# A change to a kernel

A Trainium2 kernel in raw Bass. Each change is traced through the code before it is run; then its result is given, and at the end why.

## The inputs

From the reference program:

~~~python
kernel_name = 'mk_decoder_preln_d1_seqx_r8_14d6cb'
~~~

The reference program's inputs, by name, type and shape:

~~~text
x: float32 [8, 128, 256]
ctx_2048: float32 [8, 128, 256]
L0_attn_W_dq: float32 [256, 128]
L0_attn_W_uq: float32 [128, 224]
L0_attn_W_qr: float32 [128, 32]
L0_attn_W_dkv: float32 [256, 170]
L0_attn_W_ukv: float32 [170, 480]
L0_attn_W_kr: float32 [256, 32]
L0_attn_W_o: float32 [256, 256]
L0_attn_q_ln_w: float32 [128]
L0_attn_q_ln_b: float32 [128]
L0_attn_kv_ln_w: float32 [170]
L0_attn_kv_ln_b: float32 [170]
L0_xattn_Wh: float32 [2, 128, 128]
L0_xattn_wg_w: float32 [256, 256]
L0_xattn_wo_w: float32 [256, 256]
L0_xattn_gn_gamma: float32 [256]
L0_xattn_gn_beta: float32 [256]
L0_ffn_gate_w: float32 [16, 256]
L0_ffn_w_gate_up: float32 [16, 256, 352]
L0_ffn_w_down: float32 [16, 176, 256]
L0_ffn_shared_gate_up: float32 [256, 704]
L0_ffn_shared_down: float32 [352, 256]
~~~

## The kernel

This version passes the check below. Parts that the changes do not touch are left out, as marked.

~~~python
import numpy as np
import concourse.bass as bass
from concourse import mybir
from contextlib import ExitStack
T = 128
B = 8
D = 256
KD = D // 128
H, DH = 16, 16
HN = 14
NOPE = HN * DH
ROPE = (H - HN) * DH
# ... lines 13 to 17 left out
CH = 4
NC = H // CH
HD = 128
XH = D // HD
E = 16
I = 176
# ... lines 24 to 33 left out
C_ID, C_ROPE, C_HEAD, C_DECAY = 0, 128, 128 + 4 * DH, 128 + 4 * DH + 8
C_IOTA = C_DECAY + XH * T
# ... lines 36 to 38 left out
def constants():
# ... lines 40 to 47 left out
    for h in range(XH):
        expo = (p[None, :] - p[:, None]).astype(np.float64)
        decay = np.where(expo <= 0, (1.0 - 2.0 ** (-5.0 - h)) ** expo, 0.0)
        decay = decay / np.sqrt(decay.sum(-1))[None, :] / np.sqrt(float(HD))
        c[:, C_DECAY + h * T:C_DECAY + (h + 1) * T] = decay.T
    c[:, C_IOTA:C_IOTA + E] = np.arange(E)
    return c
def routing_constants():
    c = np.zeros((128, R_N), np.float32)
    p = np.arange(128)[:, None]
    c[:, R_THR:R_THR + B] = 128.0 * np.arange(B)
    c[:, R_LOW:R_LOW + E * E] = (np.arange(E)[None, :] < np.arange(E)[:, None]).reshape(1, -1)
    c[:, R_BLK:R_BLK + BLOCKS] = np.arange(BLOCKS)
    c[:, R_SLOT:R_SLOT + T] = np.arange(T)
    c[:, R_TOK:R_TOK + B] = T * np.arange(B)
    c[:, R_TOK + B:R_TOK + 2 * B] = p + 1
    c[:, R_DUMMY:R_DUMMY + BLOCKS] = DUMMY + T * np.arange(BLOCKS) + p + 1
    return c
def bf16_constants():
# ... lines 67 to 73 stand in the diff
    ctx = ExitStack()
    with ctx:
        def sb(name, shape, dt=f32):
            return ctx.enter_context(nc.sbuf_tensor(name, shape, dt))
        def sem(name):
            return ctx.enter_context(nc.semaphore(name))
        ffn_in = nc.dram_tensor("ffn_in", [B * T, D], f32).ap()
        expert_out = nc.dram_tensor("expert_out", [DUMMY + BLOCKS * T, D], f32).ap()
        tab = sb("tab", [128, C_N])
        wm_s = sb("wm_s", [128, KD, MW])
        idf = tab[:, C_ID:C_ID + 128]
        tabr = wm_s[:].rearrange("p k n -> p (k n)")[:, 0:R_N]
        tabb = sb("tabb", [128, 2 * 128], bf16)
        maskb, trib = (tabb[:, i * 128:(i + 1) * 128] for i in range(2))
        onesb = sb("onesb", [128, 128], bf16)
# ... lines 89 to 94 left out
        wh_s = sb("wh_s", [128, XH, HD])
# ... lines 96 to 104 left out
        qx_s = sb("qx_s", [128, B, 4, T])
        ck_s = sb("ck_s", [128, XH, B, T])
        cv_s = sb("cv_s", [128, B, XH, HD])
        kbd = sb("kbd", [128, 2, 2, 8, T])
        xh = sb("xh", [128, 2, D])
        xT = sb("xT", [128, 2, KD, T])
        lat = sb("lat", [128, 2, QP + KP])
        cqT = sb("cqT", [128, 2, T])
        ckvT = sb("ckvT", [KPH, 2, 2, T])
        qk = sb("qk", [128, 2, 2 * D])
        rope_t = sb("rope_t", [128, 2, 2, 2 * ROPE])
        v_s = sb("v_s", [128, 3, H, DH + 1])
        qkT = sb("qkT", [128, 2, 4, T])
        mx = sb("mx", [128, 2, CH])
        sc_s = sb("sc_s", [128, 2, CH, T])
        pr_s = sb("pr_s", [128, 2, CH, T])
        prT = sb("prT", [128, 2, CH, T])
        rden = sb("rden", [128, 2, H])
        o_s = sb("o_s", [128, 2, D])
# ... lines 124 to 131 stand in the diff
        rs = sb("rs", [128, 2, 2, 1])
        agp = sb("agp", [128, 2, 2, 2, 2])
        vep = sb("vep", [128, 2, 2, 2])
        rsp = sb("rsp", [128, 2, 2, 2])
        ag2 = sb("ag2", [128, 2, 2, 2])
        ve2 = sb("ve2", [128, 2, 2])
        rs2 = sb("rs2", [128, 2, 2])
        LX, LX1 = range(2)
        MIX, FFN = range(2)
        bank = [ctx.enter_context(nc.psum_tensor(f"bank{i}", [128, 512], f32)) for i in range(8)]
# ... lines 142 to 169 stand in the diff
         pool_gated, pe_cross_out, dve_x2_var, pool_x2_rstd, dve_ffn_in, pe_ffn_in_T, act_ffn_in_T,
         pe_logits) = [sem(n) for n in (
            "dve_decayed pe_mix dve_mix_var pool_mix_rstd dve_mix_normed pe_mix_T act_mix_T pool_gated "
            "pe_cross_out dve_x2_var pool_x2_rstd dve_ffn_in pe_ffn_in_T act_ffn_in_T pe_logits").split()]
        act_x2, pe_shared_up = sem("act_x2"), sem("pe_shared_up")
        (dve_logits, act_router_exp, dve_top2, pe_counts, dve_block_experts) = [sem(n) for n in (
            "dve_logits act_router_exp dve_top2 pe_counts dve_block_experts").split()]
        dve_slot_hot, pe_slot_table, dve_rows, dma_ffn_in = [sem(n) for n in "dve_slot_hot pe_slot_table dve_rows dma_ffn_in".split()]
        (pe_shared_gate, act_shared_silu, dve_shared_hidden, pe_shared_T, act_shared_T, pe_shared_down,
         dve_shared_added) = [sem(n) for n in (
            "pe_shared_gate act_shared_silu dve_shared_hidden pe_shared_T act_shared_T pe_shared_down "
            "dve_shared_added").split()]
        dma_gathered = [sem(f"dma_gathered{i}") for i in range(RB)]
        dma_scattered = [sem(f"dma_scattered{i}") for i in range(RB)]
        (pe_block_T, dve_block_T, pe_expert_up, act_expert_silu, dve_hidden, pe_hidden_T, act_hidden_T,
         pe_expert_down, dve_expert_out) = [sem(n) for n in (
            "pe_block_T dve_block_T pe_expert_up act_expert_silu dve_hidden pe_hidden_T act_hidden_T "
            "pe_expert_down dve_expert_out").split()]
        dma_token_outputs = [sem(f"dma_token_outputs{i}") for i in range(B)]
        dve_first_sum, dve_second_sum, dma_out = sem("dve_first_sum"), sem("dve_second_sum"), sem("dma_out")
# ... lines 190 to 194 left out
        prr = [pr_s[:].rearrange("p r h t -> p (r h t)"), 0]
# ... lines 196 to 198 left out
        aT = carve(scr, XH * T).rearrange("p (h t) -> p h t", h=XH)
        atmp = carve(scr, XH * T).rearrange("p (h t) -> p h t", h=XH)
        yh = [xh, xb]
        yT = [xT, bxT]
# ... lines 203 to 206 left out
        xfT = ck_s
# ... lines 208 to 229 left out
        qxr = [qx_s[:].rearrange("p b k t -> p (b k t)"), 0]
        hot = carve(qxr, B * T).bitcast(bf16).rearrange("p (n t) -> p n t", n=2 * B)
        num = carve(qxr, 2 * B * BLOCKS).rearrange("p (n b) -> p n b", n=2 * B)
        num_b = carve(qxr, 2 * B * BLOCKS).bitcast(bf16).rearrange("p (f n b) -> p f n b", f=2, n=2 * B)
        bx = carve(qxr, RB * D).rearrange("p (r n) -> p r n", r=RB)
        yg = [half.rearrange("p (r k d) -> p r k d", r=B // 2, k=2) for half in
              (cv_s[:].rearrange("p b h e -> p (b h e)"), gu_s[:].rearrange("p k e n -> p (k e n)")[:, 0:B * D])]
        yg = [yg[t // (B // 2)][:, t % (B // 2)] for t in range(B)]
        bs = carve(prr, 2 * I).rearrange("p (r n) -> p r n", r=2)
        bh = carve(prr, 2 * I).rearrange("p (r n) -> p r n", r=2)
        bhT = carve(ptr, 4 * T)[0:IH, :].rearrange("p (r k t) -> p r k t", r=2, k=2)
        idx = ptr[0][:, ptr[1]:].bitcast(i32)[:, 0:2 * BLOCKS].rearrange("p (k b) -> p k b", k=2)
        ids = ptr[0][:, ptr[1] + 64:ptr[1] + 64 + 4 * BLOCKS].rearrange("p (k b) -> p k b", k=4)
        def xpart(b):
            return [i for i, (lo, hi) in enumerate(XPARTS) if lo <= b < hi][0]
        block = ctx.enter_context(nc.Block())
# ... lines 246 to 256 stand in the diff
            sp.dma_start(wq_s[:], w_q).then_inc(ld_w_q, 16)
            sp.dma_start(tabb[:], table_b).then_inc(ld_table_b, 16)
            sp.dma_start(wkv_s[:], w_kv.rearrange("(k p) n -> p k n", p=KPH)).then_inc(ld_w_kv, 16)
# ... lines 260 to 266 stand in the diff
            sp.dma_start(gn_s[:], gn.rearrange("(k p) n -> p k n", p=128)).then_inc(ld_wg_wo, 16)
            sp.dma_start(gate_s[:], gate.rearrange("(k p) n -> p k n", p=128)).then_inc(ld_gate, 16)
            sp.dma_start(sgu_s[:], s_gu_d.rearrange("(k p) n -> p k n", p=128)).then_inc(ld_shared, 16)
            for k in range(KD):
                for e in range(0, E, 4):
                    sp.dma_start(gu_s[:, k, e:e + 4, :],
                                 w_gu[e:e + 4, k * 128:(k + 1) * 128, :].rearrange("e p n -> p e n")).then_inc(ld_gate_up, 16)
            for k in range(2):
                for e in range(0, E, 8):
                    sp.dma_start(dn_s[:, k, e:e + 8, :],
                                 w_dn[e:e + 8, k * IH:(k + 1) * IH, :].rearrange("e p n -> p e n")).then_inc(ld_down, 16)
            sp.wait_ge(pe_latents, B)
            sp.dma_start(tabr, table_r).then_inc(ld_table_r, 16)
            sp.wait_ge(pe_scores, NC * B)
            sp.dma_start(sdn_s[:, 0:2, :], s_dn_d[0:256, :].rearrange("(k p) n -> p k n", p=128)).then_inc(ld_shared, 16)
            sp.dma_start(sdn_s[0:SI - 256, 2, :], s_dn_d[256:SI, :]).then_inc(ld_shared, 16)
            for q in range(PAIRS):
                sp.wait_ge(dve_ffn_in, q + 1)
                sp.dma_start(ffn_in[2 * q * T:2 * (q + 1) * T, :].rearrange("(b p) d -> p b d", b=2),
                             x1_s[:, 2 * q:2 * q + 2, :]).then_inc(dma_ffn_in, 16)
            for r in range(RB):
                sp.wait_ge(dma_scattered[r], 16 * len(range(r, BLOCKS, RB)))
            for t in range(B):
                sp.dma_start(yg[t],
                             expert_out[0:SLOTS, :].rearrange("(k b p) d -> b p k d", k=2, b=B)[t]).then_inc(dma_token_outputs[t], 16)
            sp.wait_ge(dma_out, 16 * B)
        @block.gpsimd
        def _(pool):
# ... lines 295 to 304 left out
            def expand(b, g):
                pool.wait_ge(act_qk_T, b + 1)
                if b >= 2:
                    pool.wait_ge(pe_scores, NC * (b - 2) + 2 * (g + 1))
# ... lines 309 to 313 left out
            pool.wait_ge(ld_table, 16)
            tiles = lambda b: 0 <= b < B
            for i in range(-2, B + 2):
                if tiles(i - 2):
                    rsqrt(LX1, i - 2, dve_x1_var, pool_x1_rstd)
                if tiles(i + 2):
                    rsqrt_latent(i + 2)
                if tiles(i + 1):
# ... lines 322 to 324 left out
                if tiles(i + 1):
# ... lines 326 to 329 left out
            def gate_mix(q):
# ... lines 331 to 334 left out
                nc.gpsimd.tensor_tensor(zT[q % 2][:], qx_s[:, 2 * q:2 * q + 2, 0:KD, :].rearrange("p b k t -> p k b t"),
# ... lines 336 to 356 left out
            pool.wait_ge(dma_ffn_in, 16 * PAIRS)
            pool.wait_ge(dve_rows, 1)
            for i in range(BLOCKS + LAG):
                if i < BLOCKS:
                    if i >= RB:
                        pool.wait_ge(pe_block_T, i - RB + 1)
                    pool.indirect_dma_start(bx[:, i % RB, :], None, ffn_in[:],
                                            bass.IndirectOffsetOnAxis(ap=idx[:, 0, i:i + 1], axis=0)).then_inc(dma_gathered[i % RB], 16)
                k = i - LAG
                if k >= 0:
                    pool.wait_ge(dve_expert_out, k + 1)
                    pool.indirect_dma_start(expert_out[:], bass.IndirectOffsetOnAxis(ap=idx[:, 1, k:k + 1], axis=0),
                                            by[:, k % RB, :], None).then_inc(dma_scattered[k % RB], 16)
        @block.tensor
        def _(pe):
# ... lines 372 to 379 stand in the diff
            def front_project(b):
                pe.wait_ge(act_x_T, b + 1)
                if b >= 1:
                    pe.wait_ge(dve_queries, b)
                for k in range(KD):
                    last = mm(bank[4][:, 0:MW], xT[:, b % 2, k, :], wm_s[:, k, :], start=k == 0, stop=k == KD - 1)
                last.then_inc(pe_latents, 1)
            def latent_transpose(b):
                pe.wait_ge(dve_latents_normed, b + 1)
                tr(bank[4][:, 0:T], lat[:, b % 2, 0:QP], idf)
                for k in range(2):
                    last = tr(bank[4][0:KPH, (k + 1) * T:(k + 2) * T],
                              lat[:, b % 2, QP + k * KPH:QP + (k + 1) * KPH], idf)
                last.then_inc(pe_latents_T, 1)
            def keys_values(b):
                pe.wait_ge(act_latents, b + 1)
                if b >= 3:
                    pe.wait_ge(act_attn_T, b - 2)
                for k in range(2):
                    last = mm(bank[3][:, 0:NOPE + D], ckvT[:, b % 2, k, :], wkv_s[:, k, :], start=k == 0, stop=k == 1)
                last.then_inc(pe_keys_values, 1)
                mm(bank[4][:, 0:QW], cqT[:, b % 2, :], wq_s[:], start=True, stop=True).then_inc(pe_queries, 1)
            def qk_transpose(b):
                pe.wait_ge(dve_queries, b + 1)
                pe.wait_ge(act_keys_values, b + 1)
                pe.wait_ge(act_x_T, min(b + 2, B))
                for k in range(4):
                    last = tr(bank[5][:, k * T:(k + 1) * T], qk[:, b % 2, k * 128:(k + 1) * 128], idf)
                last.then_inc(pe_qk_T, 1)
            def scores(n):
                b, c = n // NC, n % NC
                g = c // 2
                if c == 0:
                    pe.wait_ge(act_qk_T, b + 1)
                if c % 2 == 0:
                    pe.wait_ge(pool_keys_spread, 2 * b + g + 1)
                if n >= 2:
                    pe.wait_ge(dve_masked, n - 1)
                h0 = (c % 2) * CH
                o = bank[n % 2][:].rearrange("p (h k) -> p h k", h=CH)
                mm(o, qkT[:, b % 2, g, :], kbd[:, b % 2, g, h0:h0 + CH, :], start=True, stop=True).then_inc(pe_scores, 1)
            def prob_transpose(n):
                pe.wait_ge(act_exp, n + 1)
                if n >= 1:
                    pe.wait_ge(act_probs_T, n)
                for h in range(CH):
                    last = tr(bank[2][:, h * T:(h + 1) * T], pr_s[:, n % 2, h, :], idf)
                last.then_inc(pe_probs_T, 1)
            def weigh_values(n):
                b, c = n // NC, n % NC
                pe.wait_ge(act_probs_T, n + 1)
                if c == 0 and b >= 1:
                    pe.wait_ge(dve_attn_normed, b)
                for h in range(CH):
                    hh = c * CH + h
                    last = mm(bank[6][:, hh * (DH + 1):(hh + 1) * (DH + 1)], prT[:, n % 2, h, :],
                              v_s[:, b % 3, hh, :], start=True, stop=True)
                last.then_inc(pe_weighed, 1)
            def out_bank(b):
                return bank[3] if b < B - 1 else bank[0]
            def out_transpose(b):
                pe.wait_ge(dve_attn_normed, b + 1)
                if 1 <= b < B - 1:
                    pe.wait_ge(act_x1_T, b)
                if b == B - 1:
                    pe.wait_ge(dve_masked, NC * B)
                for k in range(KD):
                    last = tr(out_bank(b)[:, k * T:(k + 1) * T], o_s[:, b % 2, k * 128:(k + 1) * 128], idf)
                last.then_inc(pe_attn_T, 1)
            def out_project(b):
                pe.wait_ge(act_attn_T, b + 1)
                pe.wait_ge(act_keys_values, min(b + 4, B))
                for k in range(KD):
                    last = mm(out_bank(b)[:, 0:D], oT[:, b % 2, k, :], wout_s[:, k, :], start=k == 0, stop=k == KD - 1)
                last.then_inc(pe_attn_out, 1)
            def cross_transpose(b):
                pe.wait_ge(dve_x1_normed, b + 1)
# ... lines 457 to 504 stand in the diff
                if m == KD - 1:
                    last.then_inc(pe_gates, 1)
            def cross_residual(q):
                if q == 0:
                    pe.wait_ge(act_x1_T, B - 1)
                if q >= 2:
                    pe.wait_ge(act_x2, q - 1)
                mm(bank[cross_bank[q % 2]][:], idf, x1_s[:, 2 * q:2 * q + 2, :].rearrange("p b d -> p (b d)"),
                   start=True, stop=False, skip_group_check=True)
            tiles = lambda b: 0 <= b < B
            def attention(n):
                if 0 <= n < NC * B:
                    scores(n)
                if 0 <= n - 2 < NC * B:
                    prob_transpose(n - 2)
                if 0 <= n - 3 < NC * B:
                    weigh_values(n - 3)
            pe.wait_ge(ld_identity, 16)
# ... lines 523 to 542 stand in the diff
                if i == 2:
                    pe.wait_ge(ld_w_out, 16)
                    pe.wait_ge(ld_wg_wo, 48)
                attention(NC * i)
                if tiles(i + 1):
                    keys_values(i + 1)
                if tiles(i + 2):
                    front_transpose(i + 2)
                if i == 0:
                    pe.wait_ge(act_ctx_values, 4)
                attention(NC * i + 1)
                if tiles(i - 2):
                    out_project(i - 2)
                if tiles(i + 2):
                    front_project(i + 2)
                attention(NC * i + 2)
                if tiles(i + 1):
# ... lines 560 to 567 stand in the diff
                if i == B - 2:
                    gates(0, 1)
                if i == B - 1:
                    gates(1, 0)
                if tiles(i - 1):
                    out_transpose(i - 1)
# ... lines 574 to 597 stand in the diff
                o = bank[mix_bank[q]][:].rearrange("p (b h e) -> p b h e", b=2, h=XH)
                for h in range(XH):
                    last = mm(o[:, :, h, :], aT[:, h, :], cv_s[:, 2 * q:2 * q + 2, h, :],
                              start=h == 0, stop=h == XH - 1, skip_group_check=True)
                last.then_inc(pe_mix, 1)
            def mix_transpose(q):
                pe.wait_ge(dve_mix_normed, q + 1)
                pe.wait_ge(act_mix_T, q) if q else pe.wait_ge(act_gates, 3)
                for b in range(2):
                    for k in range(KD):
                        last = tr(bank[2][:, (2 * k + b) * T:(2 * k + b + 1) * T],
                                  yh[q % 2][:, b, k * 128:(k + 1) * 128], idf)
                last.then_inc(pe_mix_T, 1)
            def cross_out(q):
                pe.wait_ge(pool_gated, q + 1)
                for b in range(2):
                    for k in range(KD):
                        last = mm(bank[cross_bank[q % 2]][:, b * D:(b + 1) * D], zT[q % 2][:, k, b, :], wo_s[:, k, :],
                                  start=False, stop=b == 1 and k == KD - 1, skip_group_check=True)
                last.then_inc(pe_cross_out, 1)
            def ffn_transpose(q):
# ... lines 619 to 621 left out
                for b in range(2):
                    for k in range(KD):
                        last = tr(bank[4][:, (2 * k + b) * T:(2 * k + b + 1) * T],
                                  x1_s[:, 2 * q + b, k * 128:(k + 1) * 128], idf)
                last.then_inc(pe_ffn_in_T, 1)
            def router(q):
                pe.wait_ge(act_ffn_in_T, q + 1)
                for b in (2 * q, 2 * q + 1):
                    for k in range(KD):
                        last = mm(bank[5][:, b * E:(b + 1) * E], xfT[:, k, b, :], gate_s[:, k, :],
                                  start=k == 0, stop=k == KD - 1)
                last.then_inc(pe_logits, 1)
            def shared_gate(b):
                pe.wait_ge(act_ffn_in_T, b // 2 + 1)
                pe.wait_ge(dve_shared_hidden, b - 1) if b >= 2 else pe.wait_ge(act_x2, (b + 1) * PAIRS // 2)
                for k in range(KD):
                    last = mm(bank[shared_bank[b % 2][0]][:, 0:SI], xfT[:, k, b, :], sgu_s[:, k, 0:SI],
                              start=k == 0, stop=k == KD - 1)
                last.then_inc(pe_shared_gate, 1)
            def shared_up(b):
                for k in range(KD):
                    last = mm(bank[shared_bank[b % 2][1]][:, 0:SI], xfT[:, k, b, :], sgu_s[:, k, SI:2 * SI],
                              start=k == 0, stop=k == KD - 1)
                last.then_inc(pe_shared_up, 1)
            def shared_transpose(b):
                pe.wait_ge(dve_shared_hidden, b + 1)
                pe.wait_ge(act_shared_T, b) if b else pe.wait_ge(act_ffn_in_T, PAIRS)
                for k in range(3):
                    r = min(128, SI - k * 128)
                    last = tr(bank[4][0:r, k * T:(k + 1) * T], sh[:, b % 2, k * 128:k * 128 + r], idf)
                last.then_inc(pe_shared_T, 1)
            def shared_down(b):
# ... lines 654 to 656 left out
                for k in range(3):
                    r = min(128, SI - k * 128)
                    last = mm(bank[0][:, 0:D], shT[0:r, b % 2, k, :], sdn_s[0:r, k, :], start=k == 0, stop=k == 2)
                last.then_inc(pe_shared_down, 1)
            def count_pairs():
# ... lines 662 to 664 left out
                for t in range(B - 1):
                    mm(rank[:, (t + 1) * E:].rearrange("p (t e) -> p t e", e=E), onesb[:],
                       mb[:, t:t + 1, :].to_broadcast([128, B - 1 - t, E]), start=t == 0, stop=False,
                       skip_group_check=True)
                mm(rank, trib, mb[:].rearrange("p t e -> p (t e)"), start=False, stop=True, skip_group_check=True)
                for t in range(B):
                    last = mm(bank[2][:, B * E:(B + 1) * E], onesb[:], mb[:, t, :], start=t == 0, stop=t == B - 1)
                last.then_inc(pe_counts, 1)
            def slot_table():
                pe.wait_ge(dve_slot_hot, 1)
                pe.wait_ge(pool_block_numbers, 1)
                for k in range(2):
                    for t in range(B):
                        for f in range(2):
                            last = mm(bank[5][:, k * BLOCKS:(k + 1) * BLOCKS], hot[:, k * B + t, :],
                                      num_b[:, f, k * B + t, :], start=t == 0 and f == 0, stop=t == B - 1 and f == 1)
                last.then_inc(pe_slot_table, 1)
            def block_transpose(slot, nth, i):
# ... lines 683 to 685 left out
                for k in range(KD):
                    last = tr(bank[6 + slot % 2][:, k * T:(k + 1) * T], bx[:, slot, k * 128:(k + 1) * 128], idf)
                last.then_inc(pe_block_T, 1)
            def hidden_transpose(i, par):
# ... lines 690 to 692 left out
                for k in range(2):
                    last = tr(bank[1][0:IH, k * T:(k + 1) * T], bh[:, par, k * IH:(k + 1) * IH], idf)
                last.then_inc(pe_hidden_T, 1)
            def expert_up(i, par, e):
# ... lines 697 to 699 left out
                for k in range(KD):
                    last = mm(bank[2 + par][:, 0:2 * I], bxT[:, par, k, :], gu_s[:, k, bass.ds(e, 1), :],
                              start=k == 0, stop=k == KD - 1)
                last.then_inc(pe_expert_up, 1)
            def expert_down(i, par, e):
                pe.wait_ge(act_hidden_T, i + 1)
                for k in range(2):
                    last = mm(bank[4 + par][:, 0:D], bhT[:, par, k, :], dn_s[:, k, bass.ds(e, 1), :],
# ... lines 708 to 714 left out
            def step(i, j, nth):
# ... lines 716 to 721 left out
            pe.wait_ge(ld_gate, 16)
# ... lines 723 to 774 left out
            with pe.Fori(0, FULL) as nth:
                for j in range(RB):
                    step(nth * RB + (j + 2), j, nth)
            for i in range(RB * FULL + 2, BLOCKS - 1):
                step(i, i - 2 - RB * FULL, FULL)
# ... lines 780 to 798 left out
        def _(act):
            copy = lambda o, i: nc.scalar.activation(o, i, ACT.Copy)
            def exps(n):
# ... lines 802 to 804 left out
                for h in range(CH):
                    last = nc.scalar.activation(pr_s[:, n % 2, h, :], sc_s[:, n % 2, h, :], ACT.Exp,
                                                bias=mx[:, n % 2, h:h + 1])
                last.then_inc(act_exp, 1)
            def kv_out(b):
# ... lines 810 to 812 left out
                if b >= 3:
                    act.wait_ge(pe_weighed, NC * (b - 2))
                copy(qk[:, b % 2, D:D + NOPE], bank[3][:, 0:NOPE])
                copy(v_s[:, b % 3, :, 0:DH], bank[3][:, NOPE:NOPE + D].rearrange("p (h d) -> p h d", h=H)).then_inc(act_keys_values, 1)
            def ot_out(b):
                act.wait_ge(pe_attn_T, b + 1)
                if b >= 2:
                    act.wait_ge(pe_attn_out, b - 1)
                copy(oT[:, b % 2, :, :].rearrange("p k t -> p (k t)"), bank[3 if b < B - 1 else 0][:, 0:D]).then_inc(act_attn_T, 1)
            def xT_out(b):
                act.wait_ge(pe_x_T, b + 1)
                if b >= 2:
                    act.wait_ge(pe_latents, b - 1)
                copy(xT[:, b % 2, :, :].rearrange("p k t -> p (k t)"), bank[5][:, 0:D]).then_inc(act_x_T, 1)
            def qkT_out(b):
                act.wait_ge(pe_qk_T, b + 1)
                if b >= 2:
                    act.wait_ge(pe_scores, NC * (b - 1))
                    act.wait_ge(pool_keys_spread, 2 * (b - 1))
                copy(qkT[:, b % 2, :, :].rearrange("p k t -> p (k t)"), bank[5][:, 0:4 * T]).then_inc(act_qk_T, 1)
            def prT_out(n):
                act.wait_ge(pe_probs_T, n + 1)
                if n >= 2:
                    act.wait_ge(pe_weighed, n - 1)
                copy(prT[:, n % 2, :, :].rearrange("p k t -> p (k t)"), bank[2][:]).then_inc(act_probs_T, 1)
            def x1T_out(b):
# ... lines 839 to 851 stand in the diff
                act.wait_ge(pe_latents_T, b + 1)
                if b >= 2:
                    act.wait_ge(pe_queries, b - 1)
                nc.scalar.activation(cqT[:, b % 2, :], bank[4][:, 0:T], ACT.Identity, scale=lnq_s[:, 0:1], bias=lnq_s[:, 1:2])
                for k in range(2):
# ... lines 857 to 878 stand in the diff
                    prT_out(n - 2)
# ... lines 880 to 897 stand in the diff
                    kv_out(i + 1)
                if tiles(i + 2):
                    xT_out(i + 2)
                attention(NC * i + 1)
                attention(NC * i + 2)
                if tiles(i + 1):
                    qkT_out(i + 1)
                if tiles(i - 2):
                    x1T_out(i - 2)
                if i >= 0:
                    prT_out(NC * i + 1)
                if tiles(i - 1):
                    ot_out(i - 1)
                if tiles(i + 2):
                    latents_out(i + 2)
# ... lines 913 to 929 stand in the diff
                if q >= 2:
                    act.wait_ge(pool_gated, q - 1)
                for k in range(KD):
                    last = nc.scalar.activation(yT[q % 2][:, k, :, :].rearrange("p b t -> p (b t)"),
                                                bank[2][:, 2 * k * T:2 * (k + 1) * T],
                                                ACT.Identity, scale=gn_s[:, k, 0:1], bias=gn_s[:, k, 1:2])
                last.then_inc(act_mix_T, 1)
            def xfT_out(q):
                act.wait_ge(pe_ffn_in_T, q + 1)
                copy(xfT[:, :, 2 * q:2 * q + 2, :], bank[4][:].rearrange("p (k b t) -> p k b t", k=KD, b=2)).then_inc(act_ffn_in_T, 1)
            def x2_out(q):
                act.wait_ge(pe_cross_out, q + 1)
                copy(x_s[:, 2 * q:2 * q + 2, :].rearrange("p b d -> p (b d)"), bank[cross_bank[q % 2]][:]).then_inc(act_x2, 1)
            def shared_silu(b):
                act.wait_ge(pe_shared_gate, b + 1)
# ... lines 945 to 947 left out
            def shT_out(b):
# ... lines 949 to 951 left out
                copy(shT[:, b % 2, 0:2, :].rearrange("p k t -> p (k t)"), bank[4][:, 0:2 * T])
                copy(shT[0:SI - 256, b % 2, 2, :], bank[4][0:SI - 256, 2 * T:3 * T]).then_inc(act_shared_T, 1)
# ... lines 954 to 980 left out
            def hT_out(i, par, first=False):
# ... lines 982 to 984 left out
                copy(bhT[:, par, :, :].rearrange("p k t -> p (k t)"), bank[1][0:IH, 0:2 * T]).then_inc(act_hidden_T, 1)
# ... lines 986 to 1005 left out
        def _(dve):
# ... lines 1007 to 1026 left out
            def mask_max(n):
                s = bank[n % 2][:].rearrange("p (h k) -> p h k", h=CH)
                dve.wait_ge(pe_scores, n + 1)
                if n >= 2:
                    dve.wait_ge(act_exp, n - 1)
                V.scalar_tensor_tensor(sc_s[:, n % 2, :, :], s, DH ** -0.5, maskb.unsqueeze(1).to_broadcast([128, CH, T]),
                                       ALU.mult, ALU.add).then_inc(dve_masked, 1)
                dve.wait_ge(dve_masked, n + 1)
# ... lines 1035 to 1061 left out
            def out_normalize(b):
                o = bank[6][:, 0:H * (DH + 1)].rearrange("p (h d) -> p h d", h=H)
                dve.wait_ge(pe_weighed, NC * (b + 1))
                link(V.reciprocal(rden[:, b % 2, :], o[:, :, DH]))
                if b >= 2:
                    dve.wait_ge(pe_attn_T, b - 1)
                V.tensor_tensor(o_s[:, b % 2, :].rearrange("p (h d) -> p h d", h=H), o[:, :, 0:DH],
                                rden[:, b % 2, :].unsqueeze(2).to_broadcast([128, H, DH]), ALU.mult).then_inc(dve_attn_normed, 1)
            def residual_attention(b):
                dve.wait_ge(pe_attn_out, b + 1)
# ... lines 1072 to 1074 left out
            def x1_normalize(b):
                dve.wait_ge(pool_x1_rstd, b + 1)
                if b >= 2:
                    dve.wait_ge(pe_x1_T, b - 1)
# ... lines 1079 to 1082 left out
            dve.wait_ge(ld_table, 16)
            dve.wait_ge(ld_table_b, 16)
            tiles = lambda b: 0 <= b < B
            def chunk(n):
                if 0 <= n < NC * B:
                    mask_max(n)
            for i in range(-2, B):
                chunk(NC * i)
                if 0 < i + 2 < B:
                    x_normalize(i + 2)
                if tiles(i + 1):
                    q_out(i + 1)
                chunk(NC * i + 1)
                if tiles(i - 2):
                    residual_attention(i - 2)
                    x1_normalize(i - 2)
                chunk(NC * i + 2)
                if tiles(i + 2):
                    latent_variance(i + 2)
                if tiles(i - 1):
                    out_normalize(i - 1)
                if tiles(i + 2):
                    latent_normalize(i + 2)
                chunk(NC * i + 3)
# ... lines 1107 to 1113 left out
            dve.wait_ge(pe_cross_scores, B)
            link(V.tensor_tensor(atmp, bank[7][:, 0:XH * T].rearrange("p (h t) -> p h t", h=XH),
                                 tab[:, C_DECAY:C_DECAY + XH * T].rearrange("p (h t) -> p h t", h=XH), ALU.mult))
# ... lines 1117 to 1243 left out
            def bT_out(i, par, first=False):
# ... lines 1245 to 1247 left out
                V.tensor_copy(bxT[:, par, :, :].rearrange("p k t -> p (k t)"), bank[6 + par][:, 0:D]).then_inc(dve_block_T, 1)
# ... lines 1249 to 1286 left out
                    shared_add(EARLY + 1)
                    dve.wait_ge(dve_shared_added, B)
                for k in range(2):
                    for u in (t, t + 1):
                        dve.wait_ge(dve_first_sum, u + 1) if k else dve.wait_ge(dma_token_outputs[u], 16)
                        V.scalar_tensor_tensor(x_s[:, u, :], yg[u][:, k, :], top_w[k][:, u:u + 1], x_s[:, u, :],
                                               ALU.mult, ALU.add).then_inc(dve_second_sum if k else dve_first_sum, 1)
def kernel(**inputs):
    import numpy as _np
    import concourse.bacc as _bacc
    from concourse import mybir as _mybir
    from concourse.bass_utils import run_bass_kernel_spmd as _run
    g = {k: _np.asarray(v) for k, v in inputs.items()}
    def swapped(w):
        return w.reshape(w.shape[0], -1, 2, DH // 2)[:, :, ::-1, :].reshape(w.shape)
# ... lines 1302 to 1308 stand in the diff
        "w_m": _np.concatenate([g[a + "W_dq"], g[a + "W_dkv"], g[a + "W_kr"], swapped(g[a + "W_kr"])], 1),
        "w_q": _np.concatenate([g[a + "W_uq"], g[a + "W_qr"], swapped(g[a + "W_qr"])], 1),
        "w_kv": g[a + "W_ukv"],
        "w_out": g[a + "W_o"].T,
# ... lines 1313 to 1318 stand in the diff
        "gate": g["L0_ffn_gate_w"].T,
        "w_gu": g["L0_ffn_w_gate_up"],
        "w_dn": g["L0_ffn_w_down"],
        "s_gu_d": g["L0_ffn_shared_gate_up"],
        "s_dn_d": g["L0_ffn_shared_down"],
    }
    nc = _bacc.Bacc("TRN2", target_bir_lowering=False, num_devices=1)
    feed, args = {}, []
    for name, v in arrays.items():
        v = _np.ascontiguousarray(v)
        feed[f"in_{name}"] = v
        args.append(nc.dram_tensor(f"in_{name}", v.shape, _mybir.dt.from_np(v.dtype), kind="ExternalInput").ap())
    args.append(nc.dram_tensor("out_0", (B, T, D), _mybir.dt.float32, kind="ExternalOutput").ap())
    decoder_layer(nc, *args)
    r = _run(nc, [feed], core_ids=[0])
    return r.results[0]["out_0"]
~~~

## The check

Each version is built for the chip and then run in the instruction-level simulator with its race detector on. The run must end, and the outputs must be finite and agree with the reference within bounds. A version can fail by a data race, a semaphore race, a deadlock, NaN or inf, wrong values, a read of memory that it has not written, or a refusal by the build. The simulator fills memory that was never written with NaN and refuses most reads of bytes that still belong to an earlier tile.

## Change 1, to the kernel above

~~~diff
--- before.py
+++ after.py
@@ -67,7 +67,7 @@
     p = np.arange(128)
     c = np.concatenate([np.where(p[None, :] <= p[:, None], 0.0, MASKED), p[:, None] < p[None, :]], 1)
     return c.astype(mybir.dt.np(mybir.dt.bfloat16))
-def decoder_layer(nc, x, ctx_in, table, table_b, table_r, w_m, w_q, w_kv, w_out, ln_q, ln_kv, wh, wg, wo, gn,
+def decoder_layer(nc, x, ctx_in, table, table_b, table_r, w_m, w_q, w_kv, w_out, ln_q, ln_kv, wh, wh_t, wg, wo, gn,
                   gate, w_gu, w_dn, s_gu_d, s_dn_d, out):
     f32, bf16, i32 = mybir.dt.float32, mybir.dt.bfloat16, mybir.dt.int32
     ALU, ACT, AX = mybir.AluOpType, mybir.ActivationFunctionType, mybir.AxisListType
@@ -124,8 +124,8 @@
         oT = sb("oT", [128, 2, KD, T])
         xb = sb("xb", [128, 2, D])
         bxT = sb("bxT", [128, 2, KD, T])
-        cs = qx_s[:].rearrange("p b k t -> p (b k t)")[:, 0:B * D].rearrange("p (b d) -> p b d", b=B)
-        cT = pr_s[:].rearrange("p r h t -> p (r h t)").rearrange("p (h j t) -> p h j t", h=XH, j=4)
+        cT = qx_s[:].rearrange("p b k t -> p (b k t)")[:, 0:B * D].rearrange("p (h b t) -> p h b t", h=XH, b=B)
+        wht_s, whm_s = bxT[:, 0], bxT[:, 1]
         st = sb("st", [128, 2, 6])
         ag = sb("ag", [128, 2, 2, 2])
         ve = sb("ve", [128, 2, 2, 1])
@@ -142,28 +142,28 @@
         NX = 3
         XPARTS = [(0, 1), (1, 3), (3, 8)]
         ld_x = [sem(f"ld_x{i}") for i in range(NX)]
-        (ld_table, ld_table_b, ld_w_m, ld_w_q, ld_w_kv, ld_ln, ld_w_out, ld_ctx0, ld_ctx1, ld_wh,
+        (ld_table, ld_table_b, ld_w_m, ld_w_q, ld_w_kv, ld_ln, ld_w_out, ld_ctx0, ld_ctx1, ld_wh, ld_wh_t,
          ld_wg_wo, ld_gate, ld_shared, ld_gate_up, ld_down) = [sem(n) for n in (
-            "ld_table ld_table_b ld_w_m ld_w_q ld_w_kv ld_ln ld_w_out ld_ctx0 ld_ctx1 ld_wh ld_wg_wo ld_gate "
+            "ld_table ld_table_b ld_w_m ld_w_q ld_w_kv ld_ln ld_w_out ld_ctx0 ld_ctx1 ld_wh ld_wh_t ld_wg_wo ld_gate "
             "ld_shared ld_gate_up ld_down").split()]
         ld_table_r, ld_identity = sem("ld_table_r"), sem("ld_identity")
         dve_block_hot, pool_block_numbers = sem("dve_block_hot"), sem("pool_block_numbers")
         set_ones, set_pool = sem("set_ones"), sem("set_pool")
         (pe_x_T, pe_latents, pe_latents_T, pe_keys_values, pe_queries, pe_qk_T, pe_scores, pe_probs_T,
-         pe_weighed, pe_attn_T, pe_attn_out, pe_x1_T, pe_cross_queries, pe_cross_scores) = [sem(n) for n in (
+         pe_weighed, pe_attn_T, pe_attn_out, pe_x1_T, pe_cross_scores) = [sem(n) for n in (
             "pe_x_T pe_latents pe_latents_T pe_keys_values pe_queries pe_qk_T pe_scores pe_probs_T pe_weighed "
-            "pe_attn_T pe_attn_out pe_x1_T pe_cross_queries pe_cross_scores").split()]
+            "pe_attn_T pe_attn_out pe_x1_T pe_cross_scores").split()]
         pe_gates, act_gates = sem("pe_gates"), sem("act_gates")
-        pe_ctx_T, pe_ctx_keys, pe_ctx_values = sem("pe_ctx_T"), sem("pe_ctx_keys"), sem("pe_ctx_values")
+        pe_wh_square, pe_ctx_keys, pe_ctx_values = sem("pe_wh_square"), sem("pe_ctx_keys"), sem("pe_ctx_values")
         chain = sem("chain")
         (dve_x_var, dve_x_normed, dve_queries, dve_masked, dve_row_max, dve_x1, dve_x1_var,
          dve_x1_normed, dve_latents_var, dve_latents_normed, dve_attn_normed) = [sem(n) for n in (
             "dve_x_var dve_x_normed dve_queries dve_masked dve_row_max dve_x1 dve_x1_var dve_x1_normed "
             "dve_latents_var dve_latents_normed dve_attn_normed").split()]
         (act_exp, act_keys_values, act_attn_T, act_x_T, act_qk_T, act_probs_T, act_x1_T,
-         act_cross_queries, act_latents, act_ctx_T, act_ctx_keys, act_ctx_values) = [sem(n) for n in (
-            "act_exp act_keys_values act_attn_T act_x_T act_qk_T act_probs_T act_x1_T act_cross_queries "
-            "act_latents act_ctx_T act_ctx_keys act_ctx_values").split()]
+         act_latents, act_wh_square, act_ctx_keys, act_ctx_values) = [sem(n) for n in (
+            "act_exp act_keys_values act_attn_T act_x_T act_qk_T act_probs_T act_x1_T "
+            "act_latents act_wh_square act_ctx_keys act_ctx_values").split()]
         (pool_x_rstd, pool_latents_rstd, pool_x1_rstd, pool_keys_spread) = [sem(n) for n in (
             "pool_x_rstd pool_latents_rstd pool_x1_rstd pool_keys_spread").split()]
         (dve_decayed, pe_mix, dve_mix_var, pool_mix_rstd, dve_mix_normed, pe_mix_T, act_mix_T,
@@ -246,11 +246,11 @@
         @block.sync
         def _(sp):
             xv = x.rearrange("b p d -> p b d")
-            cv = ctx_in.rearrange("b p d -> p b d")
             sp.dma_start(x_s[:, 0:1, :], xv[:, 0:1, :]).then_inc(ld_x[0], 16)
             sp.dma_start(tab[:, C_ID:C_ID + 128], table[:, C_ID:C_ID + 128]).then_inc(ld_identity, 16)
             sp.dma_start(wm_s[:], w_m.rearrange("(k p) n -> p k n", p=128)).then_inc(ld_w_m, 16)
-            sp.dma_start(cs[:, 0:4, :], cv[:, 0:4, :]).then_inc(ld_ctx0, 16)
+            sp.dma_start(wht_s, wh_t.rearrange("h p n -> p h n")).then_inc(ld_wh_t, 16)
+            sp.dma_start(cT[:, :, 0:4, :], ctx_in[:, :, 0:4, :]).then_inc(ld_ctx0, 16)
             sp.dma_start(wh_s[:], wh.rearrange("h p n -> p h n")).then_inc(ld_wh, 16)
             sp.dma_start(tab[:, C_ROPE:], table[:, C_ROPE:]).then_inc(ld_table, 16)
             sp.dma_start(x_s[:, 1:3, :], xv[:, 1:3, :]).then_inc(ld_x[1], 16)
@@ -260,7 +260,7 @@
             sp.dma_start(lnq_s[:], ln_q).then_inc(ld_ln, 16)
             sp.dma_start(lnkv_s[:], ln_kv.rearrange("(k p) n -> p k n", p=KPH)).then_inc(ld_ln, 16)
             sp.dma_start(x_s[:, 3:8, :], xv[:, 3:8, :]).then_inc(ld_x[2], 16)
-            sp.dma_start(cs[:, 4:8, :], cv[:, 4:8, :]).then_inc(ld_ctx1, 16)
+            sp.dma_start(cT[:, :, 4:8, :], ctx_in[:, :, 4:8, :]).then_inc(ld_ctx1, 16)
             sp.dma_start(wout_s[:], w_out.rearrange("(k p) n -> p k n", p=128)).then_inc(ld_w_out, 16)
             sp.dma_start(wg_s[:], wg.rearrange("(k p) n -> p k n", p=128)).then_inc(ld_wg_wo, 16)
             sp.dma_start(wo_s[:], wo.rearrange("(k p) n -> p k n", p=128)).then_inc(ld_wg_wo, 16)
@@ -372,8 +372,6 @@
             mm, tr = nc.tensor.matmul, nc.tensor.transpose
             def front_transpose(b):
                 pe.wait_ge(dve_x_normed, b + 1)
-                if b >= 5:
-                    pe.wait_ge(act_cross_queries, b - 4)
                 for k in range(KD):
                     last = tr(bank[5][:, k * T:(k + 1) * T], xh[:, b % 2, k * 128:(k + 1) * 128], idf)
                 last.then_inc(pe_x_T, 1)
@@ -457,48 +455,39 @@
                 for k in range(KD):
                     last = tr(out_bank(b)[:, k * T:(k + 1) * T], xb[:, b % 2, k * 128:(k + 1) * 128], idf)
                 last.then_inc(pe_x1_T, 1)
-            def cross_queries(b):
+            def cross_scores(b):
                 pe.wait_ge(act_x1_T, b + 1)
-                pe.wait_ge(act_qk_T, min(b + 4, B))
-                if b == B - 1:
-                    pe.wait_ge(dve_masked, NC * B)
                 for h in range(XH):
-                    last = mm(bank[5 if b < B - 1 else 1][:, h * T:(h + 1) * T], wh_s[:, h, :], qx_s[:, b, XH + h, :],
-                              start=True, stop=True)
-                last.then_inc(pe_cross_queries, 1)
-            def cross_scores(b):
-                pe.wait_ge(act_cross_queries, b + 1)
-                for h in range(XH):
-                    last = mm(bank[7][:, h * T:(h + 1) * T], ck_s[:, h, b, :], qx_s[:, b, h, :],
+                    last = mm(bank[7][:, h * T:(h + 1) * T], ck_s[:, h, b, :], qx_s[:, b, XH + h, :],
                               start=b == 0 and h == 0, stop=b == B - 1, skip_group_check=True)
                 last.then_inc(pe_cross_scores, 1)
-            def ctx_part(g, step):
-                if step == 0:
-                    pe.wait_ge((ld_ctx0, ld_ctx1)[g], 16)
+            def wh_square():
+                pe.wait_ge(ld_wh_t, 16)
+                for h in range(XH):
+                    last = mm(bank[6][:, h * HD:(h + 1) * HD], wht_s[:, h, :], wht_s[:, h, :], start=True, stop=True)
+                last.then_inc(pe_wh_square, 1)
+            def ctx_keys(g):
+                pe.wait_ge((ld_ctx0, ld_ctx1)[g], 16)
+                pe.wait_ge(act_wh_square, 1)
+                for h in range(XH):
+                    if g:
+                        pe.wait_ge(act_ctx_values, 2)
+                    mm(bank[h][:].rearrange("p (j t) -> p j t", j=4), whm_s[:, h, :], cT[:, h, 4 * g:4 * g + 4, :],
+                       start=True, stop=True).then_inc(pe_ctx_keys, 1)
+            def ctx_values(g):
+                pe.wait_ge(ld_wh, 16)
+                pe.wait_ge(act_ctx_keys, XH * (g + 1))
+                for j in range(4):
                     for h in range(XH):
-                        for j in range(4):
-                            last = tr(bank[6 + h][:, j * T:(j + 1) * T], cs[:, 4 * g + j, h * HD:(h + 1) * HD], idf)
-                        last.then_inc(pe_ctx_T, 1)
-                if step == 1:
-                    pe.wait_ge(ld_wh, 16)
-                    for h in range(XH):
-                        pe.wait_ge(act_ctx_T, XH * g + h + 1)
-                        if g:
-                            pe.wait_ge(act_ctx_values, 2)
-                        mm(bank[h][:], wh_s[:, h, :], cT[:, h, :, :], start=True, stop=True).then_inc(pe_ctx_keys, 1)
-                if step == 2:
-                    pe.wait_ge(act_ctx_keys, XH * (g + 1))
-                    for j in range(4):
-                        for h in range(XH):
-                            last = mm(bank[1 + j // 2][:, (j % 2) * D + h * HD:(j % 2) * D + (h + 1) * HD],
-                                      cT[:, h, j, :], wh_s[:, h, :], start=True, stop=True)
-                        if j % 2:
-                            last.then_inc(pe_ctx_values, 1)
+                        last = mm(bank[1 + j // 2][:, (j % 2) * D + h * HD:(j % 2) * D + (h + 1) * HD],
+                                  cT[:, h, 4 * g + j, :], wh_s[:, h, :], start=True, stop=True)
+                    if j % 2:
+                        last.then_inc(pe_ctx_values, 1)
             def gates(q, m):
                 if q < 2 and m == 0:
                     pe.wait_ge(act_gates, 1) if q else pe.wait_ge(dve_queries, B)
                 if q == 3 and m == 0:
-                    pe.wait_ge(act_cross_queries, B - 1)
+                    pe.wait_ge(act_qk_T, B)
                 for k in range(KD):
                     last = mm(bank[gate_bank[q]][:, 2 * m * T:2 * (m + 1) * T], wg_s[:, k, m * 128:(m + 1) * 128],
                               qx_s[:, 2 * q:2 * q + 2, XH + k, :], start=k == 0, stop=k == KD - 1)
@@ -523,20 +512,19 @@
             front_transpose(0)
             pe.wait_ge(ld_w_m, 16)
             front_project(0)
-            ctx_part(0, 0)
-            ctx_part(0, 1)
+            wh_square()
+            ctx_keys(0)
             latent_transpose(0)
-            ctx_part(0, 2)
+            ctx_values(0)
             pe.wait_ge(ld_w_q, 16)
             pe.wait_ge(ld_w_kv, 16)
             front_transpose(1)
             keys_values(0)
-            ctx_part(1, 0)
             front_project(1)
             qk_transpose(0)
-            ctx_part(1, 1)
+            ctx_keys(1)
             latent_transpose(1)
-            ctx_part(1, 2)
+            ctx_values(1)
             pe.wait_ge(ld_table_b, 16)
             pe.wait_ge(act_ctx_keys, 4)
             for i in range(B):
@@ -560,8 +548,6 @@
                     qk_transpose(i + 1)
                 if tiles(i - 2):
                     cross_transpose(i - 2)
-                if tiles(i - 3):
-                    cross_scores(i - 3)
                 if i == B - 2:
                     gates(0, 0)
                 attention(NC * i + 3)
@@ -574,24 +560,21 @@
                 if tiles(i + 2):
                     latent_transpose(i + 2)
                 if tiles(i - 2):
-                    cross_queries(i - 2)
+                    cross_scores(i - 2)
             out_project(B - 2)
             attention(NC * B)
             attention(NC * B + 1)
             attention(NC * B + 2)
-            cross_scores(B - 3)
             cross_transpose(B - 2)
             gates(1, 1)
             out_transpose(B - 1)
-            cross_queries(B - 2)
             out_project(B - 1)
             cross_scores(B - 2)
             gates(2, 0)
             gates(2, 1)
             cross_transpose(B - 1)
-            cross_queries(B - 1)
+            cross_scores(B - 1)
             gates(3, 0)
-            cross_scores(B - 1)
             cross_residual(0)
             def cross_mix(q):
                 pe.wait_ge(dve_decayed, 1)
@@ -839,13 +822,8 @@
                 act.wait_ge(pe_x1_T, b + 1)
                 copy(qx_s[:, b, XH:XH + KD, :].rearrange("p k t -> p (k t)"),
                      bank[3 if b < B - 1 else 0][:, 0:D]).then_inc(act_x1_T, 1)
-            def queries_out(b):
-                act.wait_ge(pe_cross_queries, b + 1)
-                copy(qx_s[:, b, 0:XH, :].rearrange("p k t -> p (k t)"),
-                     bank[5 if b < B - 1 else 1][:, 0:XH * T]).then_inc(act_cross_queries, 1)
             def gates_out(q):
                 act.wait_ge(pe_gates, q + 1)
-                act.wait_ge(pe_cross_scores, 2 * (q + 1))
                 nc.scalar.activation(qx_s[:, 2 * q:2 * q + 2, 0:KD, :], bank[gate_bank[q]][:].rearrange("p (k b t) -> p b k t", k=KD, b=2),
                                      ACT.Relu).then_inc(act_gates, 1)
             def latents_out(b):
@@ -857,22 +835,18 @@
                     last = nc.scalar.activation(ckvT[:, b % 2, k, :], bank[4][0:KPH, (k + 1) * T:(k + 2) * T],
                                                 ACT.Identity, scale=lnkv_s[:, k, 0:1], bias=lnkv_s[:, k, 1:2])
                 last.then_inc(act_latents, 1)
-            def ctx_out(g, step):
-                if step == 0:
-                    for h in range(XH):
-                        act.wait_ge(pe_ctx_T, XH * g + h + 1)
-                        if g:
-                            act.wait_ge(pe_ctx_values, 2)
-                        copy(cT[:, h, :, :].rearrange("p j t -> p (j t)"), bank[6 + h][:]).then_inc(act_ctx_T, 1)
-                if step == 1:
-                    for h in range(XH):
-                        act.wait_ge(pe_ctx_keys, XH * g + h + 1)
-                        copy(ck_s[:, h, 4 * g:4 * g + 4, :].rearrange("p j t -> p (j t)"), bank[h][:]).then_inc(act_ctx_keys, 1)
-                if step == 2:
-                    for j in range(2):
-                        act.wait_ge(pe_ctx_values, 2 * g + j + 1)
-                        copy(cv_s[:, 4 * g + 2 * j:4 * g + 2 * j + 2, :, :].rearrange("p j h t -> p (j h t)"),
-                             bank[1 + j][:]).then_inc(act_ctx_values, 1)
+            def wh_square_out():
+                act.wait_ge(pe_wh_square, 1)
+                copy(whm_s.rearrange("p h n -> p (h n)"), bank[6][:, 0:XH * HD]).then_inc(act_wh_square, 1)
+            def ctx_keys_out(g):
+                for h in range(XH):
+                    act.wait_ge(pe_ctx_keys, XH * g + h + 1)
+                    copy(ck_s[:, h, 4 * g:4 * g + 4, :].rearrange("p j t -> p (j t)"), bank[h][:]).then_inc(act_ctx_keys, 1)
+            def ctx_values_out(g):
+                for j in range(2):
+                    act.wait_ge(pe_ctx_values, 2 * g + j + 1)
+                    copy(cv_s[:, 4 * g + 2 * j:4 * g + 2 * j + 2, :, :].rearrange("p j h t -> p (j h t)"),
+                         bank[1 + j][:]).then_inc(act_ctx_values, 1)
             tiles = lambda b: 0 <= b < B
             def attention(n):
                 if 0 <= n - 2 < NC * B:
@@ -880,18 +854,17 @@
                 if 0 <= n < NC * B:
                     exps(n)
             xT_out(0)
-            ctx_out(0, 0)
-            ctx_out(0, 1)
+            wh_square_out()
+            ctx_keys_out(0)
             act.wait_ge(ld_ln, 32)
             latents_out(0)
-            ctx_out(0, 2)
+            ctx_values_out(0)
             xT_out(1)
             kv_out(0)
-            ctx_out(1, 0)
             qkT_out(0)
-            ctx_out(1, 1)
+            ctx_keys_out(1)
             latents_out(1)
-            ctx_out(1, 2)
+            ctx_values_out(1)
             for i in range(B):
                 attention(NC * i)
                 if tiles(i + 1):
@@ -913,17 +886,13 @@
                 exps(NC * i + 3)
                 if i == B - 2:
                     gates_out(0)
-                if tiles(i - 2):
-                    queries_out(i - 2)
             attention(NC * B)
             attention(NC * B + 1)
             x1T_out(B - 2)
             gates_out(1)
             ot_out(B - 1)
-            queries_out(B - 2)
             gates_out(2)
             x1T_out(B - 1)
-            queries_out(B - 1)
             gates_out(3)
             def yT_out(q):
                 act.wait_ge(pe_mix_T, q + 1)
@@ -1302,7 +1271,7 @@
     a = "L0_attn_"
     arrays = {
         "x": g["x"],
-        "ctx_in": g["ctx_2048"],
+        "ctx_in": g["ctx_2048"].reshape(B, T, XH, HD).transpose(3, 2, 0, 1),
         "table": constants(),
         "table_b": bf16_constants(),
         "table_r": routing_constants(),
@@ -1313,6 +1282,7 @@
         "ln_q": _np.stack([g[a + "q_ln_w"], g[a + "q_ln_b"]], 1),
         "ln_kv": _np.stack([g[a + "kv_ln_w"], g[a + "kv_ln_b"]], 1),
         "wh": g["L0_xattn_Wh"],
+        "wh_t": g["L0_xattn_Wh"].transpose(0, 2, 1),
         "wg": g["L0_xattn_wg_w"],
         "wo": g["L0_xattn_wo_w"],
         "gn": _np.stack([g["L0_xattn_gn_gamma"], g["L0_xattn_gn_beta"]], 1),
~~~

### Trace

1. The hunks in order.
   - Signature: `wh_t` is added after `wh`.
   - Buffers: `cs` is dropped, `cT` moves from `pr_s` to the first 2048 floats of `qx_s`, and `wht_s`, `whm_s` are the two halves of `bxT`.
   - Semaphores: four go (`pe_cross_queries`, `act_cross_queries`, `pe_ctx_T`, `act_ctx_T`). Three come (`ld_wh_t`, `pe_wh_square`, `act_wh_square`).
   - SP: a `wh_t` load is added, and both context loads go straight into `cT`.
   - PE: a `front_transpose` wait is dropped, `cross_queries` goes, `cross_scores` reads `qx_s[:, b, XH + h]`, and `ctx_part` becomes `wh_square` (bank 6), `ctx_keys` (banks 0, 1) and `ctx_values` (banks 1, 2). `gates(3, 0)` waits on `act_qk_T`.
   - PE schedule: prologue, loop and tail are reordered.
   - ACT: `queries_out` goes, `gates_out` loses its `pe_cross_scores` wait, and `ctx_out` is split.
   - Host: `ctx_in` is permuted and `wh_t` added.

2. Is the algebra the same? Before, keys were c·Wh and queries x·Wh, so the score was c·Wh·Whᵀ·x. Now `wht_s` holds Whᵀ per head, and `mm(..., wht_s[:, h, :], wht_s[:, h, :])` computes lhsT.T @ rhs = Wh·Whᵀ = M, which is symmetric. `ctx_keys` gives M·c, and `cross_scores` gives (M·c)ᵀ·x, with context rows as before. Values still use `cT` and `wh_s`. The arithmetic agrees.

3. Do the layouts agree? `reshape(B, T, XH, HD).transpose(3, 2, 0, 1)` gives [128, 2, 8, 128], the p, h, b, t that `cT` declares. `cT` sits at h·1024 + b·128 + t, at most 2047 of 4096 floats. `bxT[:, 0]` is [128, 2, 128], matching `wh_t` rearranged to p h n. Argument order `wh, wh_t, wg` matches the dictionary, and `ascontiguousarray` settles the strides.

4. Does every read have a writer first? `wht_s`: `pe.wait_ge(ld_wh_t, 16)`. `whm_s`: ACT copies from bank 6 after `pe_wh_square` 1, and PE waits on `act_wh_square` 1. `cT`: `ctx_keys(g)` waits on `ld_ctx0` or `ld_ctx1` at 16, and `ctx_values(g)` follows on the same engine. `wh_s`: `ld_wh` 16. Covered.

5. Banks in the prologue. `wh_square` writes bank 6, and its reader has finished before `ctx_keys(0)`, long before `weigh_values(0)` writes there. `ctx_keys(0)` fills banks 0 and 1 (512 fp32 each, one bank). `ctx_values(0)` waits `act_ctx_keys` 2, then writes bank 1 for j=0,1 and bank 2 for j=2,3. `ctx_keys(1)` waits `act_ctx_values` 2, so both were read. `ctx_values(1)` waits `act_ctx_keys` 4. The loop then waits `act_ctx_keys` 4 before bank 0, and `act_ctx_values` 4 before `attention(1)` uses bank 1. Groups in one bank are each start and stop in one matmul, so the bit clearing harms no partial sum.

6. Can the prologue deadlock? ACT runs xT(0), square, keys(0), latents(0), values(0), xT(1), kv(0), qkT(0), keys(1), latents(1), values(1). PE issues their producers in the same order: front_transpose(0), wh_square, ctx_keys(0), latent_transpose(0), ctx_values(0), front_transpose(1), keys_values(0), qk_transpose(0), ctx_keys(1), latent_transpose(1), ctx_values(1). `front_project(1)` needs `act_x_T` 2, which precedes `kv_out(0)`. No cycle.

7. Does `cT` in `qx_s` get overwritten early? The first writer is `x1T_out(0)` into floats 256 to 511, at i=2 after `pe_x1_T` 1. That increment comes from a PE matmul issued after both `ctx_values`, and the Trainium skill's TensorE page states that matmuls start and complete in program order. `gates_out` writes slots 0:KD later still, after `pe_gates`. `whm_s` and `wht_s` are next overwritten through `yT[1]`, after `pe_mix_T`, also later on PE.

8. Does dropping the wait in `front_transpose` expose bank 5? At iteration i the last bank 5 result is `qk_transpose(i)`. `scores(4i)` runs just before `front_transpose(i + 2)` and waits `act_qk_T` i+1, which is that read's completion. In the other direction `qk_transpose(i + 1)` waits `act_x_T`. For i=5, `front_transpose(7)` follows `act_qk_T` 6. The queries that needed the old wait are no longer in bank 5.

9. Does `gates_out` need its lost wait? It kept ReLU results from overwriting queries in slots 0:XH while PE read them. `cross_scores` now reads slots XH and XH+1, which `gates_out` does not write. So the hazard went with the queries.

10. `gates` operands and banks. `gates(0, 0)` at i=6 needs `act_x1_T` 2; `cross_scores(3)` at i=5 waited 4. `gates(1, 0)` at i=7 needs 4; `cross_scores(4)` at i=6 waited 5. `gates(2, 0)` needs 6; `cross_scores(6)` waited 7. `gates(3, 0)` needs 8; `cross_scores(7)` now precedes it and waits 8. The `gate_bank` line is left out. If `gates(3, 0)` uses bank 5, as its old wait implies, `act_qk_T` B covers the last ACT read there.

11. Tail waits that left with `cross_queries(B - 1)`. `dve_masked` NC·B is still waited in `out_transpose(B - 1)`, covering banks 0 and 1. `act_x1_T` B is kept in `cross_scores(B - 1)`. PE tail waits: `out_project(7)` needs `act_attn_T` 8, and ACT reaches `ot_out(7)` after `x1T_out(6)` and `gates_out(1)`, whose producers `cross_transpose(6)` and `gates(1, 1)` PE issued earlier. `x1T_out(7)` needs `cross_transpose(7)`, which PE issues after `gates(2, 1)`, feeding `gates_out(2)`. No circle. `gates(3, 1)` is in left-out lines.

12. `cross_scores` in the loop: i=2 gives b=0 with the start flag clearing bank 7; h=1 then overwrites clear columns, and later tiles accumulate. Its wait `act_x1_T` i−1 was already met in `out_transpose(i - 1)`. It increments eight times in all, matching `dve.wait_ge(pe_cross_scores, B)`. No other printed line writes bank 7 meanwhile.

13. Forecast. No fault was found. The riskiest new access is `cT` inside `qx_s`, whose reuse is ordered by PE program order into `pe_x1_T`; next is bank 5 without its old wait, closed by `act_qk_T` in `scores`. What remains uncertain is the bank tables and any left-out line that used a dropped name. The version should pass.

Verdict before the run: it passes the check (chance of passing: 90 in 100).

### Result

The version passed the check. It also gave the right result on a Trainium2 chip.

## Why change 1 passed

A near version failed with a data race:

~~~text
RaceCondition: Single-core race (core 0)
WRITE(qx_s) without proper synchronization with prior op READ(qx_s) which is PE instruction #497, but this WRITE is only synchronized with PE instructions through #496.
Prior Instruction I-1279 :  PE Matmult wait:S[act_qk_T]>=8 out=[dt.float32@bank5_set:[[512, 128], [1, 256]]] in=[dt.float32@qx_s_set+3328:[[4096, 128], [512, 2], [1, 128]], dt.float32@wg_s_set:[[512, 128], [1, 128]]] start_tensor_calc=True stop_tensor_calc=False tile_size=(128, 128) tile_position=(0, 0) 
[cut]
~~~

From that version to this one:

~~~diff
--- before.py
+++ after.py
@@ -574,6 +574,6 @@
             gates(2, 1)
             cross_transpose(B - 1)
+            cross_scores(B - 1)
             gates(3, 0)
-            cross_scores(B - 1)
             cross_residual(0)
             def cross_mix(q):
~~~

`gates(3, 0)` is the place that the near version breaks. Its first matmul reads slot `XH + k` of tiles 6 and 7, and tile 7's part is written by ACT in `x1T_out(7)`. The old order put `cross_queries(B - 1)`, with its `act_x1_T` wait for 8, before this gate. That block is now gone, and `gates` itself waits here only for `act_qk_T` B, which says nothing about `x1T_out(7)`. The line that keeps it right is `pe.wait_ge(act_x1_T, b + 1)` inside `cross_scores(B - 1)`, now placed ahead of `gates(3, 0)` on the same engine.

The near version has those two calls swapped. Its message names the PE read: I-1279, `S[act_qk_T]>=8`, output bank5, offset `qx_s_set+3328`, which is 6·512 + 2·128, so `gates(3, 0)` with k = 0. The WRITE's own line is cut. It is likely the copy in `x1T_out(7)`, which waits `pe_x1_T` 8; #496 is then likely the last transpose of `cross_transpose(B - 1)`, issued just before.

The message supplies the rule: a write must be ordered with a prior read of the same bytes. The code supplies the intended order, in which the gate reads after that copy. No chip run of the near version is shown.

The trace in hindsight. The forecast was right. Step 10 decided it: "`gates(3, 0)` needs 8; `cross_scores(7)` now precedes it and waits 8" is exactly what the near version lacked. Step 11 repeats it for the removed `cross_queries(B - 1)`. 

Step 13 ranked `cT` and bank 5 above this access, though the near version broke at this one. Step 10 inferred bank 5 for `gates(3, 0)` from the old wait, since the `gate_bank` line is left out; the near version's message prints bank5 as the output. Step 11 left `gates(3, 1)` to unseen lines, and step 13 left the bank tables and dropped names open. The simulator pass settles those for the simulator, and the separate chip run gave the right result.

To carry over. When a stage is removed, list the semaphore waits that later instructions on the same engine relied on it for. Then check that a remaining wait, such as `act_x1_T` in `cross_scores(B - 1)`, still stands before each reader of the same buffer.
